# A change to a kernel

A Trainium2 kernel in raw Bass. Each change is traced through the code before it is run; then its result is given, and at the end why.

## The inputs

From the reference program:

~~~python
kernel_name = 'mk_seq_preln_d1_jaxref_r8_dae108'
_drawn_inputs = setup_inputs
def setup_inputs(seed: int=0):
    np.random.seed(seed)
    _w = jnp.asarray
    def _L0_attn_setup():
        import jax, jax.numpy as jnp
        import numpy as np
        HIDDEN = 512
        HEADS = 32
        D_K = HIDDEN // HEADS
        key = jax.random.key(seed)
        ks = jax.random.split(key, 5)
        scale = 1.0 / np.sqrt(HIDDEN)
        x = jax.random.normal(ks[0], (2, 256, HIDDEN), dtype=jnp.float32)
        w_q = jax.random.uniform(ks[1], (HIDDEN, HIDDEN), jnp.float32, -scale, scale)
        w_k = jax.random.uniform(ks[2], (HIDDEN, HIDDEN), jnp.float32, -scale, scale)
        w_v = jax.random.uniform(ks[3], (HIDDEN, HIDDEN), jnp.float32, -scale, scale)
        w_o = jax.random.uniform(ks[4], (HIDDEN, HIDDEN), jnp.float32, -scale, scale)
        return {'x': x, 'w_q': w_q, 'w_k': w_k, 'w_v': w_v, 'w_o': w_o}
    _L0_attn_in = _L0_attn_setup()
    def _L0_ffn_setup():
        import jax, jax.numpy as jnp
        import numpy as np
        H, F, E, K = (512, 800, 8, 2)
        B, S = (1, 64)
        key = jax.random.key(seed)
        k0, k1, k2, k3, k4 = jax.random.split(key, 5)
        x = jax.random.normal(k0, (B, S, H), dtype=jnp.float32)
        gate_w = jax.random.normal(k1, (E, H), dtype=jnp.float32) * 0.02
        w1 = jax.random.normal(k2, (E, F, H), dtype=jnp.float32) * 0.02
        w3 = jax.random.normal(k3, (E, F, H), dtype=jnp.float32) * 0.02
        w2 = jax.random.normal(k4, (E, H, F), dtype=jnp.float32) * 0.02
        return {'x': x, 'gate_w': gate_w, 'w1': w1, 'w2': w2, 'w3': w3}
    _L0_ffn_in = _L0_ffn_setup()
    _d = {'L0_attn_x': _L0_attn_in['x'], 'L0_attn_w_q': _L0_attn_in['w_q'], 'L0_attn_w_k': _L0_attn_in['w_k'], 'L0_attn_w_v': _L0_attn_in['w_v'], 'L0_attn_w_o': _L0_attn_in['w_o'], 'L0_ffn_gate_w': _L0_ffn_in['gate_w'], 'L0_ffn_w1': _L0_ffn_in['w1'], 'L0_ffn_w2': _L0_ffn_in['w2'], 'L0_ffn_w3': _L0_ffn_in['w3']}
    _x0 = _d['L0_attn_x']
    _d['L0_attn_x'] = jax.random.normal(jax.random.fold_in(jax.random.key(seed), 1), (2, 512, 512), dtype=_x0.dtype)
    del _x0
    return _d
def setup_inputs(seed=0):
    import zlib
    import numpy as np
    out = dict(_drawn_inputs(seed))
    spreads = {}
    factors = {'L0_attn_w_q': 5.831,
     'L0_attn_w_k': 4.907,
     'L0_attn_w_v': 3.023,
     'L0_attn_w_o': 3.0,
     'L0_ffn_gate_w': 3.956,
     'L0_ffn_w1': 3.502,
     'L0_ffn_w2': 3.421,
     'L0_ffn_w3': 3.413}
    for name, (base, spread) in spreads.items():
        noise = np.random.default_rng([zlib.crc32(name.encode()), seed]).standard_normal(out[name].shape)
        drawn = base * np.exp(spread * noise) if base else spread * noise
        out[name] = jnp.asarray(drawn.astype(out[name].dtype))
    for name, factor in factors.items():
        out[name] = (out[name] * factor).astype(out[name].dtype)
    return out
~~~

## The kernel

This version passes the check below. Parts that the changes do not touch are left out, as marked.

~~~python
import concourse.bass as bass
from concourse import mybir
from contextlib import ExitStack
P = 128
B, S, HID = 2, 512, 512
NH, D = 32, 16
T = B * S
NT = T // P
TPB = S // P
HC = HID // P
E, F, TOPK = 8, 800, 2
FC = -(-F // P)
FTAIL = F - (FC - 1) * P
STACK = 3 * FTAIL
GH = 4
NG = B * NH // GH
UNITS = 8
PROD = 3
ROWS = PROD * D
MROW = 64 + ROWS
RING = 3
ROW = 100
SUBS = 3
CAP = SUBS * ROW
MT = (T * TOPK - E) // CAP + E
LT = -(-T * TOPK // CAP)
NSUB = MT * SUBS
RANKS = 1024
UNIT = 2 * HC * P
TUNIT = 2 * HC * FTAIL
NU = FC
LOADS = ((0, 2), (2, 4), (4, NU))
W13 = (FC - 1) * UNIT + TUNIT
PARTS = 5
EPS = 1e-5
def moe_layer(nc: bass.Bass, x, wq, wk, wv, wo, gw, w13, w2, w2t, out):
    f32, f32r, bf16 = mybir.dt.float32, mybir.dt.float32r, mybir.dt.bfloat16
    i32, u32 = mybir.dt.int32, mybir.dt.uint32
    ALU, ACT, AX = mybir.AluOpType, mybir.ActivationFunctionType, mybir.AxisListType
    xn2_dram = nc.dram_tensor("xn2_rows", [T, HID], f32, kind="Internal").ap()
    ctx = ExitStack()
    with ctx:
        def sem(name):
            return ctx.enter_context(nc.semaphore(name))
        def sb(c, name, shape, dt=f32):
            return c.enter_context(nc.sbuf_tensor(name, shape, dt))
# ... lines 47 to 54 left out
        e_of = sb(ctx, "e_of", [P, NT, E])
        e_before = sb(ctx, "e_before", [P, E, E])
        tile_of = sb(ctx, "tile_of", [P, MT, E])
        sub_of = sb(ctx, "sub_of", [P, NSUB])
        full_at = sb(ctx, "full_at", [P, E, T // CAP + 1])
        row_of = sb(ctx, "row_of", [P, ROW])
        token_parts = sb(ctx, "token_parts", [P, 2, TOPK, NT])
        dump_1 = sb(ctx, "dump_1", [P, MT, SUBS])
        gw_sb = sb(ctx, "gw_sb", [P, HC, E])
        proj = ExitStack()
        q_hi = sb(proj, "q_hi", [P, NT, S], f32r)
        q_lo = sb(proj, "q_lo", [P, NT, S], f32r)
        k_hi = sb(proj, "k_hi", [P, NT, S], f32r)
        k_lo = sb(proj, "k_lo", [P, NT, S], f32r)
        o_all = q_hi[:, :, :].bitcast(f32)
        wo_sb = q_lo[:, 0:HC, :].bitcast(f32)
        w_raw = [t[:, HC:2 * HC, :].bitcast(f32) for t in (q_lo, k_lo, k_hi)]
        att = ExitStack()
        q_shape, k_shape = [P, 2, 4, S], [P, 4, S]
        q0 = sb(att, "q_stack0", q_shape, f32r)
        k0 = sb(att, "k_stack0", k_shape, f32r)
        v_ones = sb(att, "v_ones", [P, NT, NH, D, 2])
        sum_rec = sb(att, "sum_rec", [P, 2, GH * S // P])
        rec_row = sb(att, "rec_row", [P, S])
        pro = ExitStack()
        w_hi, w_lo = zip(*((sb(pro, f"w{n}_hi", [P, HC, HID], f32r), sb(pro, f"w{n}_lo", [P, HC, HID], f32r))
                           for n in "qkv"))
        pro.close()
        q1 = sb(att, "q_stack1", q_shape, f32r)
        k1 = sb(att, "k_stack1", k_shape, f32r)
        q2 = sb(att, "q_stack2", q_shape, f32r)
        k2 = sb(att, "k_stack2", k_shape, f32r)
        qs, ks = (q0, q1, q2), (k0, k1, k2)
        pro = ExitStack()
        x_sb = sb(pro, "x_sb", [P, NT, HID])
        xnT_hi = sb(pro, "xnT_hi", [P, HC, S], f32r)
        xnT_lo = sb(pro, "xnT_lo", [P, HC, S], f32r)
        pro.close()
        probs_t = sb(att, "probs_t", [P, 2, GH, S])
        o_raw = sb(att, "o_raw", [P, 2, S])
        rec_all = sb(att, "rec_all", [P, S])
        o_norm = sb(att, "o_norm", [P, 2, S])
        att.close()
        proj.close()
        w13_hi = sb(ctx, "w13_hi", [P, W13], f32r)
        w13_lo = sb(ctx, "w13_lo", [P, W13], f32r)
        w2_hi = sb(ctx, "w2_hi", [P, FC, HID], f32r)
        x1 = sb(ctx, "x1", [P, NT, HID])
        xn2 = sb(ctx, "xn2", [P, NT, HID])
        xn2T = k_lo[:, 0:4, :].bitcast(f32).rearrange("p a (c t) -> p a c t", c=HC)
        w13_sb = sb(ctx, "w13_sb", [P, W13])
# ... lines 106 to 162 left out
        ps4 = ctx.enter_context(nc.psum_tensor("ps4", [P, 4, 512], f32))
        ps2 = ctx.enter_context(nc.psum_tensor("ps2", [P, 2, 512], f32))
        ps_o = ctx.enter_context(nc.psum_tensor("ps_o", [P, 512], f32))
        ps_m = ctx.enter_context(nc.psum_tensor("ps_m", [P, 512], f32))
        banks = [ps4[:, i, :] for i in range(4)] + [ps2[:, i, :] for i in range(2)] + [ps_o[:, :], ps_m[:, :]]
        NB = len(banks)
        s_x = [sem(f"s_x{b}") for b in range(B)]
# ... lines 170 to 176 left out
        s_xn = sem("s_xn")
        s_job = sem("s_job")
        s_ja = sem("s_ja")
        s_jd = sem("s_jd")
        s_stack = [sem(f"s_stack{r}") for r in range(RING)]
        s_row = [sem(f"s_row{r}") for r in range(4)]
        s_ones = sem("s_ones")
        s_sn = sem("s_sn")
        s_mx = sem("s_mx")
        s_mt = sem("s_mt")
# ... lines 187 to 216 left out
        N_CONST = 13
        jobs = []
        for b in range(B):
            jobs += [("t", b, i) for i in range(TPB)]
            jobs += [(kind, b, i) for kind in "qk" for i in range(HC)]
            jobs += [("v", b, i) for i in range(TPB)]
        n_of = {j: n for n, j in enumerate(jobs)}
        a_count = [n + 1 for n in range(len(jobs))]
        d_count, c = [], 0
        for j in jobs:
            c += j[0] in "tqk"
            d_count.append(c)
        nj = len(jobs) // B
        bank_of = [n % NB for n in range(nj)] + [(0, 1, 2, 3, 6)[n % 5] for n in range(nj)]
        job_bank = [banks[k] for k in bank_of]
        early = [divmod(n, 4 * TPB) for n in range(8 * TPB)]
        between = [[early.pop(0) for _ in range(0 if n < TPB - 1 else 2 + n % 2) if early] for n in range(nj)]
        def job_read(eng, n):
            if jobs[n][0] in "tqk":
                eng.wait_ge(s_jd, d_count[n])
            eng.wait_ge(s_ja, a_count[n])
        def head_at(g, j):
            at = (g // 2) % RING
            return qs[at][:, j % 2, 2 * (g % 2) + j // 2, :], ks[at][:, 2 * (g % 2) + j // 2, :]
        def scores_at(u2):
            j, qt = divmod(u2, TPB)
            return j, qt, (j % 2) * 8 + (j // 2) * TPB + qt
        turns = []
        for s in range(-2, NG):
            turns += [(s + 2, u2) for u2 in range(2)]
            turns += [(s + 1, "maxima")] * (s + 1 >= 0)
            turns += [(s + 2, u2) for u2 in range(2, 4 * TPB)]
        turns = [t for t in turns if t[0] < NG]
        turns += [(t, "projection") for t in range(TPB)] + [(t, "router") for t in range(NT)]
        max_banks = [ps2[:, 0, :], ps2[:, 1, :], ps_m[:, :]]
        turn_of = {t: n for n, t in enumerate(turns)}
        def tiles_taken(eng):
            eng.wait_ge(s_slot, 1)
            return eng.value_load(more_i[0:1, 0:1], min_val=0, max_val=MT - LT) + LT
        def unit_at(u):
            return u * UNIT, UNIT if u < NU - 1 else TUNIT
        y_banks = (ps2[:, 0, :], ps2[:, 1, :], ps_o[:, :])
        def rows_bank(i, m):
            return (ps_m[:, :], ps2[:, 0, :], ps2[:, 1, :])[m] if isinstance(i, int) and i == 0 else ps_m[:, :]
        def max_bank(g, what):
            return max_banks[turn_of[g, what] % 3]
        def max_bank_free(eng, g, what):
            n = turn_of[g, what] - 3
            if n >= 0:
                before, what = turns[n]
                if what in ("maxima", "projection", "router"):
                    eng.wait_ge({"maxima": s_mr, "projection": s_res, "router": s_t2e}[what], before + 1)
                else:
                    eng.wait_ge(s_mx, before * 16 + what + 1)
        block = ctx.enter_context(nc.Block())
        @block.sync
        def _(sp):
            x_t = x.rearrange("(n p) h -> p n h", p=P)
            for half, done in ((0, s_x[0]), (1, s_x_more)):
                at = slice(half * TPB // 2, (half + 1) * TPB // 2)
                sp.dma_start(x_sb[:, at, :], x_t[:, at, :]).then_inc(done, 16)
            for to, w, done in zip(w_raw, (wq, wk, wv), s_w):
                sp.dma_start(to, w.rearrange("p (c e) -> p c e", c=HC)).then_inc(done, 16)
            sp.dma_start(x_sb[:, TPB:NT, :], x_t[:, TPB:NT, :]).then_inc(s_x[1], 16)
            sp.wait_ge(s_zero, 3)
            for m in range(SUBS):
                sp.dma_start(out[T + m * P:T + (m + 1) * P, :], rec_row[:, :]).then_inc(s_init, 16)
            def ready(pair):
                if pair != 1:
                    sp.wait_ge(s_ones, 2 * min(pair + 1, RING))
                if pair >= RING:
                    sp.wait_ge(s_st, UNITS * (2 * (pair - RING) + 2))
                sp.wait_ge(s_jd, d_count[n_of["k", pair // HC, pair % HC]])
            def stack(pair, pars, kinds):
                at = pair % RING
                for par in pars:
                    for part, (qsrc, ksrc) in enumerate(((q_hi, k_hi), (q_lo, k_hi), (q_hi, k_lo))):
                        dst = slice(64 * par + D * part, 64 * par + D * (part + 1))
                        for kind in kinds:
                            to, frm = (qs[at][dst, par, :, :], qsrc) if kind == "q" else (ks[at][dst, :, :], ksrc)
                            sp.dma_start(to.bitcast(f32),
                                         frm[64 * par:64 * par + 64, pair, :].bitcast(f32)).then_inc(s_stack[at], 16)
            for s in range(-4, NG + 2):
                g = s + 1
                if 0 <= g < NG:
                    sp.wait_ge(s_mr, g + 1)
                    for par in range(2):
                        sp.dma_start(qs[(g // 2) % RING][MROW:MROW + 1, par, 2 * (g % 2):2 * (g % 2) + 2, :].bitcast(f32)
                                     .rearrange("a p (t c) -> a (p t) c", c=P),
                                     max_rows[8 * par:8 * par + 8, g % 2, :].bitcast(f32)).then_inc(s_row[g % 4], 16)
                g = s - 2
                if 0 <= g < NG:
                    sp.wait_ge(s_rc, g + 1)
                    if g >= 1:
                        sp.wait_ge(s_sh, g)
                    sp.dma_start(rec_row[1:P:2 * D, :], sum_rec[:, g % 2, :]).then_inc(s_rb, 16)
                g = s - 1
                if 0 <= g < NG:
                    sp.wait_ge(s_or, g + 1)
                    if g >= 2:
                        sp.wait_ge(s_rb, 16 * (g - 1))
                    sp.dma_start(sum_rec[:, g % 2, :], o_raw[1:P:2 * D, g % 2, :]).then_inc(s_so[g % 2], 16)
                if s in (-4, -3) or s >= 0:
                    pair = (s + 4) // 2
                    if pair < NG // 2:
                        if s % 2 == 0:
                            ready(pair)
                        stack(pair, [s % 2], "qk")
                elif s == -2:
                    sp.wait_ge(s_ones, 3)
                    ready(1)
                    stack(1, range(2), "q")
                elif s == -1:
                    sp.wait_ge(s_ones, 4)
                    stack(1, range(2), "k")
                g = s - 2
                if g >= 0:
                    sp.wait_ge(s_on, g + 1)
                    sp.dma_start(o_all[64 * (g % 2):64 * (g % 2) + 64, g // 2, :],
                                 o_norm[0:P:2, g % 2, :]).then_inc(s_oc[g % 2], 16)
                if g == 8:
                    sp.dma_start(wo_sb, wo.rearrange("p (c e) -> p c e", c=HC)).then_inc(s_wo, 16)
                    sp.dma_start(gw_sb[:, :, :], gw.rearrange("p (c e) -> p c e", c=HC)).then_inc(s_gw, 16)
                if s in (NG - 2, NG - 1):
                    b = s - (NG - 2)
                    sp.wait_ge(s_st, UNITS * (NG - 2))
                    sp.dma_start(x1[:, b * TPB:(b + 1) * TPB, :], x_t[:, b * TPB:(b + 1) * TPB, :]).then_inc(s_x[b], 16)
            sp.wait_ge(s_pv, TPB * NG)
            sp.wait_ge(s_on, NG)
            def of_tile(i):
                return (sp.value_load(tile_i[0:1, bass.ds(i, 1)], min_val=0, max_val=E - 1),
                        sp.value_load(new_i[0:1, bass.ds(i, 1)], min_val=0, max_val=1))
            def load13(q, e, cond):
                u0, u1 = LOADS[q]
                at = slice(unit_at(u0)[0], sum(unit_at(u1 - 1)))
                sp.dma_start(w13_sb[:, at], w13[bass.ds(e, 1), :, at].rearrange("a p n -> (a p) n"),
                             cond=cond).then_inc(s_w13[q], 16)
            def load2(e, cond):
                sp.dma_start(w2_sb[:, 0:FC - 1, :].rearrange("p c f -> p (c f)"),
                             w2[bass.ds(e, 1), :, :].rearrange("a p n -> (a p) n"), cond=cond).then_inc(s_w2, 16)
                sp.dma_start(w2_sb[0:STACK, FC - 1, :],
                             w2t[bass.ds(e, 1), :, :].broadcast_to([3, FTAIL, HID]), cond=cond).then_inc(s_w2, 16)
            def ahead(i):
                e, new = of_tile(i)
                for q, (_, u1) in enumerate(LOADS):
                    sp.wait_ge(s_lo13, NU * (i - 1) + u1)
                    load13(q, e, new)
                for h in range(3):
                    sp.wait_ge(s_lo2[h], i)
                load2(e, new)
# ... lines 367 to 383 left out
            ahead(1)
            n = tiles_taken(sp)
            with sp.Fori(1, MT - 1) as i:
                with sp.If(i < n - 1):
                    ahead(i + 1)
        @block.gpsimd
        def _(pool):
            pool.memset(ident[:, :], 0.0).then_inc(s_zero, 1)
            pool.memset(before_b[:, :], 1.0).then_inc(s_zero, 1)
            pool.memset(rec_row[:, :], 0.0).then_inc(s_zero, 1)
            pool.wait_ge(s_zero, 3)
            pool.affine_select(out=ident[:, :], in_=ident[:, :], compare_op=ALU.not_equal, fill=1.0,
                               base=0, pattern=[[-1, P]], channel_multiplier=1).then_inc(s_const, 1)
            pool.affine_select(out=before_b[:, :], in_=before_b[:, :], compare_op=ALU.is_gt, fill=0.0,
                               base=0, pattern=[[1, P]], channel_multiplier=-1).then_inc(s_const, 1)
            pool.memset(ones_b[:, :], 1.0).then_inc(s_const, 1)
            pool.memset(v_ones[:, :, :, :, 1], 1.0).then_inc(s_const, 1)
            def prepare(r):
                pool.memset(qs[r][:, :, :, :].bitcast(f32), 0.0).then_inc(s_ones, 1)
                pool.memset(ks[r][:, :, :].bitcast(f32), 1.0).then_inc(s_ones, 1)
            prepare(0)
            pool.iota(e_of[:, :, :], pattern=[[0, NT], [1, E]], base=0, channel_multiplier=0,
                      allow_small_or_imprecise_dtypes=True).then_inc(s_const, 1)
            pool.iota(tile_of[:, :, :], pattern=[[1, MT], [0, E]], base=0, channel_multiplier=0,
                      allow_small_or_imprecise_dtypes=True).then_inc(s_const, 1)
            pool.iota(row_of[:, :], pattern=[[1, ROW]], base=0, channel_multiplier=0,
                      allow_small_or_imprecise_dtypes=True).then_inc(s_const, 1)
            pool.iota(sub_of[:, :], pattern=[[1, NSUB]], base=0, channel_multiplier=0,
                      allow_small_or_imprecise_dtypes=True).then_inc(s_const, 1)
            pool.iota(full_at[:, :, :], pattern=[[0, E], [CAP, T // CAP + 1]], base=0, channel_multiplier=0,
                      allow_small_or_imprecise_dtypes=True).then_inc(s_const, 1)
            pool.iota(token_parts[:, 0, :, :], pattern=[[0, TOPK], [P, NT]], base=0, channel_multiplier=0,
                      allow_small_or_imprecise_dtypes=True).then_inc(s_const, 1)
            pool.iota(token_parts[:, 1, :, :], pattern=[[0, TOPK], [0, NT]], base=1, channel_multiplier=1,
                      allow_small_or_imprecise_dtypes=True).then_inc(s_const, 1)
            pool.iota(dump_1[:, :, :], pattern=[[0, MT], [P, SUBS]], base=T + 1, channel_multiplier=1,
                      allow_small_or_imprecise_dtypes=True).then_inc(s_const, 1)
            pool.memset(e_before[:, :, :], 1.0).then_inc(s_zt, 1)
            pool.wait_ge(s_zt, 1)
            pool.affine_select(out=e_before[:, :, :], in_=e_before[:, :, :], compare_op=ALU.is_gt, fill=0.0,
                               base=0, pattern=[[1, E], [-1, E]], channel_multiplier=0).then_inc(s_const, 1)
            pool.wait_ge(s_job, n_of["q", 1, HC - 1] + 1)
            pool.memset(q1[:, :, :, :].bitcast(f32), 0.0).then_inc(s_ones, 1)
            pool.wait_ge(s_job, n_of["k", 1, HC - 1] + 1)
            pool.memset(k1[:, :, :].bitcast(f32), 1.0).then_inc(s_ones, 1)
            pool.wait_ge(s_job, len(jobs))
            prepare(2)
            for g in range(NG):
                pool.wait_ge(s_sh, g + 1)
                if g >= 2:
                    pool.wait_ge(s_oc[g % 2], 16 * (g // 2))
                pool.tensor_tensor(o_norm[:, g % 2, :], o_raw[:, g % 2, :], rec_all[:, :],
                                   ALU.mult).then_inc(s_on, 1)
            pool.wait_ge(s_pv, TPB * NG)
            pool.memset(w2_sb[:, FC - 1, :], 0.0).then_inc(s_tail, 1)
            def rows_in(i, count):
                pool.tensor_copy(from_now[0:ROW, :], from_row[0:ROW, bass.ds(SUBS * i, SUBS)]).then_inc(s_now, 1)
                pool.wait_ge(s_now, count)
                pool.tensor_tensor(carrier[:, SUBS:], dump_1[:, 0, 0:1], dump_1[:, 0, 0:1], ALU.add)
                for m in range(SUBS):
                    pool.indirect_dma_start(
                        out=xg[0:ROW, m, :], out_offset=None, in_=xn2_dram[:, :],
                        in_offset=bass.IndirectOffsetOnAxis(ap=from_now[0:ROW, m:m + 1], axis=0)).then_inc(s_xg[m], 16)
            def add_rows(i, count):
                pool.tensor_copy(to_now[0:ROW, :], to_row[0:ROW, bass.ds(SUBS * i, SUBS)]).then_inc(s_now, 1)
                pool.wait_ge(s_now, count)
                for m in range(SUBS):
                    pool.wait_ge(s_ye, SUBS * i + m + 1)
                    pool.tensor_tensor(carrier[:, m:m + 1], dump_1[:, 0, 0:1], dump_1[:, 0, 0:1], ALU.add)
                    pool.indirect_dma_start(
                        out=out[:, :], out_offset=bass.IndirectOffsetOnAxis(ap=to_now[0:ROW, m:m + 1], axis=0),
                        in_=y_sb[0:ROW, m, :], in_offset=None, compute_op=ALU.add).then_inc(s_add[m], 16)
            def added(i):
                for m in range(SUBS):
                    pool.wait_ge(s_add[m], 16 * i)
            def step(i, more=True):
                if more:
                    pool.wait_ge(s_xt, SUBS * (i + 1))
                    rows_in(i + 1, 2 * i + 2)
                if not (isinstance(i, int) and i == 0):
                    added(i)
                add_rows(i, 2 * i + (3 if more else 2))
            pool.wait_ge(s_where, 1)
            pool.wait_ge(s_rows, 16 * B)
# ... lines 468 to 478 left out
        def _(pe):
            pe.wait_ge(s_const, 1)
            def three(o, x_hi, x_lo, w_hi, w_lo, start, stop):
                pe.matmul(o, x_hi, w_hi, start=start, stop=False)
                pe.matmul(o, x_hi, w_lo, start=False, stop=False)
                return pe.matmul(o, x_lo, w_hi, start=False, stop=stop)
            def pv(g, kc):
                if not 0 <= g < NG:
                    return
                pe.wait_ge(s_ex, UNITS * g + 2 * (kc + 1))
                if kc == 0 and g >= 1:
                    pe.wait_ge(s_or, g)
                for j in range(GH):
                    last = pe.matmul(ps_o[32 * j:32 * j + 32, :],
                                     v_ones[:, (g // 8) * TPB + kc, (g % 8) * GH + j, :, :].rearrange("p d o -> p (d o)"),
                                     probs_t[:, kc % 2, j, :], start=(kc == 0), stop=(kc == TPB - 1),
                                     tile_position=(0, 32 * j))
                last.then_inc(s_pv, 1)
            def max_t(g):
                pe.wait_ge(s_mx, 16 * (g + 1))
                max_bank_free(pe, g, "maxima")
                pe.transpose(max_bank(g, "maxima")[0:4 * GH, 0:P], neg_max[:, g % 2, :], ident[:, :]).then_inc(s_mt, 1)
            def key_max(g, u2):
                if g >= NG:
                    return
                j, qt, _ = scores_at(u2)
                q, k = head_at(g, j)
                max_bank_free(pe, g, u2)
                pe.matmul(max_bank(g, u2), q[0:MROW, qt * P:(qt + 1) * P],
                          k[0:MROW, :], start=True, stop=True).then_inc(s_sn, 1)
            def scores(g, u):
                if not 0 <= g < NG:
                    return
                n = g * UNITS + u
                if n >= 2:
                    pe.wait_ge(s_ex, n - 1)
                kc, half = divmod(u, 2)
                for c in range(2):
                    q, k = head_at(g, 2 * half + c)
                    last = pe.matmul(ps4[:, 2 * (n % 2) + c, :], k[0:MROW + 1, kc * P:(kc + 1) * P],
                                     q[0:MROW + 1, :], start=True, stop=True)
                last.then_inc(s_st, 1)
            for n, (kind, b, i) in enumerate(jobs):
                before = [m for m in range(n) if bank_of[m] == bank_of[n]]
                if before:
                    job_read(pe, before[-1])
                o = job_bank[n]
                if kind == "t":
                    pe.wait_ge(s_xn, b * TPB + i + 1)
                    for c in range(HC):
                        last = pe.transpose(o[:, c * P:(c + 1) * P], x_sb[:, b * TPB + i, c * P:(c + 1) * P], ident[:, :])
                else:
                    which = "qkv".index(kind)
                    pe.wait_ge(s_wl, which + 1)
                    pe.wait_ge(s_jd, d_count[n_of[("t", b, TPB - 1)]])
                    at = slice(i * P, (i + 1) * P)
                    for c in range(HC):
                        x2 = [t[:, c, :] for t in (xnT_hi, xnT_lo)]
                        w2 = [t[which][:, c, :] for t in (w_hi, w_lo)]
                        if kind == "v":
                            last = three(o, *(t[:, at] for t in x2), *w2, c == 0, c == HC - 1)
                        else:
                            last = three(o, *(t[:, at] for t in w2), *x2, c == 0, c == HC - 1)
                last.then_inc(s_job, 1)
                if b == 1:
                    if between[n - nj] and (0, 0) == between[n - nj][0]:
                        pe.wait_ge(s_ja, a_count[nj - 1])
                        pe.wait_ge(s_jd, d_count[nj - 1])
                        pe.wait_ge(s_stack[0], 16 * 12)
                    for g, u2 in between[n - nj]:
                        if (g, u2) == (1, 2):
                            max_t(0)
                        key_max(g, u2)
            pe.wait_ge(s_const, N_CONST)
            pe.wait_ge(s_ja, a_count[-1])
            pe.wait_ge(s_jd, d_count[-1])
            def project(o, t, c0, c1):
                b, qt = divmod(t, TPB)
                for c in range(c0, c1):
                    last = pe.matmul(o, o_all[:, b * HC + c, qt * P:(qt + 1) * P], wo_sb[:, c, :],
                                     start=(c == 0), stop=(c == HC - 1))
                return last
            def packed(n):
                for r in range(2):
                    pe.wait_ge(s_oc[r], 16 * n // 2)
            def projection(t):
                pe.wait_ge(s_wo, 16)
                packed(NG // B)
                max_bank_free(pe, t, "projection")
                project(max_bank(t, "projection"), t, 0, HC).then_inc(s_op, 1)
            for s in range(0, NG + 1):
                ga = s + 2
                if ga < NG and ga % 2 == 0:
                    pe.wait_ge(s_stack[(ga // 2) % RING], 16 * 12 * (ga // 2 // RING + 1))
                if 0 <= s < NG:
                    pe.wait_ge(s_row[s % 4], 32 * (s // 4 + 1))
                for p in range(TPB):
                    key_max(ga, 4 * p)
                    key_max(ga, 4 * p + 1)
                    if p < 2:
                        pv(s - 1, p + 2)
                    else:
                        pv(s, p - 2)
                    if p == 0 and 0 <= s + 1 < NG:
# ... lines 583 to 593 left out
            for t in range(TPB, NT):
                project(ps4[:, t % TPB, :], t, 0, HC - 1)
            packed(NG)
            for t in range(TPB, NT):
                project(ps4[:, t % TPB, :], t, HC - 1, HC).then_inc(s_op, 1)
            pe.wait_ge(s_gw, 16)
            pe.wait_ge(s_or, NG)
            for b in range(B):
                tiles = range(b * TPB, (b + 1) * TPB)
                for t in tiles:
                    pe.wait_ge(s_xn2, t + 1)
                    max_bank_free(pe, t, "router")
                    o = max_bank(t, "router")
                    for c in range(HC):
                        last = pe.transpose(o[:, c * P:(c + 1) * P], xn2[:, t, c * P:(c + 1) * P], ident[:, :])
                    last.then_inc(s_t2, 1)
                for t in tiles:
                    pe.wait_ge(s_t2e, t + 1)
                    for c in range(HC):
                        last = pe.matmul(ps_o[:, t * E:(t + 1) * E], xn2T[:, t % TPB, c, :], gw_sb[:, c, :],
                                         start=(c == 0), stop=(c == HC - 1))
                    last.then_inc(s_lg, 1)
            pe.wait_ge(s_pick, 1)
            pk = picks[:, :, :].rearrange("p t e -> p (t e)")
            for d in range(1, NT):
                pe.matmul(ps_m[:, d * E:NT * E], ones_b[:, :], pk[:, 0:(NT - d) * E],
                          start=(d == 1), stop=False, skip_group_check=True)
            pe.matmul(ps_m[:, 0:NT * E], before_b[:, :], pk, start=False, stop=True, skip_group_check=True)
            for t in range(NT):
                last = pe.matmul(ps2[:, 0, 0:E], ones_b[:, :], pk[:, t * E:(t + 1) * E],
                                 start=(t == 0), stop=(t == NT - 1))
            last.then_inc(s_rank, 1)
            for k in range(TOPK):
                pe.wait_ge(s_hot, k + 1)
                for t in range(NT):
                    last = pe.matmul(ps4[0:ROW, 0, 0:PARTS * NSUB], row_hot[:, k, t, :],
                                     of_slot[:, k, t, :, :].rearrange("p a m -> p (a m)"),
                                     start=(k == 0 and t == 0), stop=(k == TOPK - 1 and t == NT - 1))
            last.then_inc(s_inv, 1)
            def rows_in(i, m):
                pe.wait_ge(s_xg[m], 16 * (i + 1))
                first = isinstance(i, int) and i == 0
                if not first:
                    pe.wait_ge(s_xl, SUBS * i + m)
                for c in range(HC):
                    last = pe.transpose(rows_bank(i, m)[:, c * ROW:(c + 1) * ROW], xg[0:ROW, m, c * P:(c + 1) * P],
                                        ident[0:ROW, 0:ROW])
                last.then_inc(s_xt, 1)
            def up(i):
                first = isinstance(i, int) and i == 0
                pe.wait_ge(s_xl, SUBS * (i + 1))
                for u in range(NU):
# ... lines 646 to 649 left out
                    wide = size // (2 * HC)
                    pair = 2 * (u % 2)
                    if u < NU - 1:
                        for half, done in ((0, s_ug), (1, s_up)):
                            if u >= 2:
                                pe.wait_ge((s_silu, s_act)[half], NU * i + u - 1)
                            for c in range(HC):
                                w = slice(at + (half * HC + c) * wide, at + (half * HC + c + 1) * wide)
                                last = three(ps4[:, pair + half, 0:CAP], w13_hi[:, w], w13_lo[:, w], xgT_hi[:, c, :],
                                             xgT_lo[:, c, :], c == 0, c == HC - 1)
                            last.then_inc(done, 1)
                    else:
                        pe.wait_ge(s_silu, NU * i + u - 1)
                        for c in range(HC):
                            w = slice(at + 2 * c * wide, at + 2 * (c + 1) * wide)
                            last = three(ps4[0:2 * wide, pair, 0:CAP], w13_hi[:, w], w13_lo[:, w], xgT_hi[:, c, :],
                                         xgT_lo[:, c, :], c == 0, c == HC - 1)
                        last.then_inc(s_up, 1)
            def down(i, m):
                first = isinstance(i, int) and i == 0
                if not first:
                    pe.wait_ge(s_ye, SUBS * (i - 1) + m + 1)
                rows = slice(m * ROW, (m + 1) * ROW)
                for c in range(FC):
                    if m == 0 and c in (0, FC // 2):
# ... lines 675 to 677 left out
                    if c < FC - 1:
                        three(y_banks[m][0:ROW, :], act_hi[:, c, rows], act_lo[:, c, rows], w2_hi[:, c, :],
                              w2_lo[:, c, :], c == 0, False)
                    else:
                        if m == 0:
                            pe.wait_ge(s_lo2[2], i + 1)
                        pe.matmul(y_banks[m][0:ROW, :], act_hi[0:STACK, c, rows], w2_hi[0:STACK, c, :],
                                  start=False, stop=True).then_inc(s_down, 1)
            def step(i, more=True):
                up(i)
                for m in range(SUBS):
                    if more:
                        rows_in(i + 1, m)
                    down(i, m)
# ... lines 692 to 700 left out
        def _(a):
            def root(n, t0):
                a.wait_ge(s_var, n)
                a.activation(rstd[:, t0:t0 + TPB], rstd[:, t0:t0 + TPB], ACT.Sqrt).then_inc(s_std, 1)
            def weights(which):
                a.wait_ge(s_w[which], 16)
                a.activation(w_hi[which][:, :, :], w_raw[which], ACT.Copy).then_inc(s_wh, 1)
            def maxima(g):
                a.wait_ge(s_mt, g + 1)
                if g >= 2:
                    a.wait_ge(s_row[(g - 2) % 4], 32 * ((g - 2) // 4 + 1))
                a.activation(max_rows[:, g % 2, :], max_bank(g, "maxima")[0:4 * GH, 0:P], ACT.Copy).then_inc(s_mr, 1)
            root(1, 0)
            weights(0)
            for n, (kind, b, i) in enumerate(jobs):
                o = job_bank[n]
                if (kind, b, i) == ("q", 0, 0):
                    weights(1)
                    weights(2)
                    root(2, TPB)
                a.wait_ge(s_job, n + 1)
                if kind == "t":
                    a.activation(xnT_hi[:, :, i * P:(i + 1) * P], o.rearrange("p (c t) -> p c t", c=HC),
                                 ACT.Copy).then_inc(s_ja, 1)
                elif kind == "v":
                    a.activation(v_ones[:, b * TPB + i, :, :, 0], o.rearrange("p (h d) -> p h d", d=D),
                                 ACT.Copy).then_inc(s_ja, 1)
                else:
                    hi = q_hi if kind == "q" else k_hi
                    a.activation(hi[:, b * HC + i, :], o, ACT.Copy).then_inc(s_ja, 1)
                if b == 1 and (1, 2) in between[n - nj]:
                    maxima(0)
            for s in range(0, NG + 1):
                for u in range(UNITS):
# ... lines 735 to 744 left out
                    if 0 <= s < NG:
                        n = s * UNITS + u
                        kc, half = divmod(u, 2)
                        m = s * TPB + kc
                        if m >= 2 and half == 0:
                            a.wait_ge(s_pv, m - 1)
                        a.wait_ge(s_st, n + 1)
                        a.activation(probs_t[:, kc % 2, 2 * half:2 * half + 2, :], ps4[:, 2 * (n % 2):2 * (n % 2) + 2, :],
                                     ACT.Exp, scale=D ** -0.5).then_inc(s_ex, 1)
            for t in range(NT):
# ... lines 755 to 763 left out
            def split13(i, u):
                first = isinstance(i, int) and i == 0
                a.wait_ge(s_w13[min(u // 2, len(LOADS) - 1)], 16 * (i + 2))
                if not first:
                    a.wait_ge(s_up, NU * (i - 1) + u + 1)
                at = slice(unit_at(u)[0], sum(unit_at(u)))
                a.activation(w13_hi[:, at], w13_sb[:, at], ACT.Copy).then_inc(s_hi13, 1)
            def split2(i, h):
                a.wait_ge(s_w2, 32 * (i + 2))
                if not (isinstance(i, int) and i == 0):
                    a.wait_ge(s_down, SUBS * i)
                c = slice(FC // 2, FC) if h else slice(0, FC // 2)
                a.activation(w2_hi[:, c, :], w2_sb[:, c, :], ACT.Copy).then_inc(s_hi2, 1)
            def silu(i, u):
# ... lines 778 to 790 left out
                else:
                    a.activation(gate[:, u % 2, :], ps4[:, 2 * (u % 2), 0:CAP], ACT.Silu).then_inc(s_silu, 1)
            def inner_hi(i, u):
                a.wait_ge(s_act, NU * i + u + 1)
                if not (isinstance(i, int) and i == 0):
                    a.wait_ge(s_down, SUBS * i)
                if u < NU - 1:
                    a.activation(act_hi[:, u, :], act[:, u % 2, :], ACT.Copy).then_inc(s_ah, 1)
                else:
                    at = slice(FTAIL, 2 * FTAIL)
                    a.activation(act_hi[0:FTAIL, u, :], act[at, u % 2, :], ACT.Copy)
                    a.activation(act_hi[at, u, :], act[at, u % 2, :], ACT.Copy).then_inc(s_ah, 1)
            def rows_hi(i, m):
                a.wait_ge(s_xt, SUBS * i + m + 1)
                if not (isinstance(i, int) and i == 0):
                    a.wait_ge(s_up, NU * i)
                a.activation(xgT_hi[:, :, m * ROW:(m + 1) * ROW],
                             rows_bank(i, m)[:, 0:HC * ROW].rearrange("p (c t) -> p c t", c=HC), ACT.Copy).then_inc(s_xh, 1)
            def y_out(i, m):
                a.wait_ge(s_down, SUBS * i + m + 1)
                if not (isinstance(i, int) and i == 0):
                    a.wait_ge(s_add[m], 16 * i)
                a.activation(y_sb[0:ROW, m, :], y_banks[m][0:ROW, :], ACT.Copy,
                             scale=inv[0:ROW, 1, bass.ds(SUBS * i + m, 1)]).then_inc(s_ye, 1)
            def step(i, more=True):
                for u in range(NU):
                    silu(i, u)
# ... lines 818 to 841 left out
        def _(v):
            chain, norms = [0], [0]
            def link(ins):
                chain[0] += 1
                ins.then_inc(s_dve, 1)
                v.wait_ge(s_dve, chain[0])
            def norm(src, dst, t0, n, done, half=None):
                for t in range(t0, t0 + n):
                    if half is not None and t == t0 + n // 2:
                        v.wait_ge(half, 16)
                    ins = v.bn_stats(stats[:, t, :], src[:, t, :])
                link(ins)
# ... lines 854 to 864 left out
            def weights(which):
                v.wait_ge(s_wh, which + 1)
                v.tensor_tensor(w_lo[which][:, :, :], w_raw[which], w_hi[which][:, :, :].bitcast(f32),
                                ALU.subtract).then_inc(s_wl, 1)
            def norm_x(b):
                v.wait_ge(s_x[b], 16)
                norm(x_sb, lambda t: x_sb[:, t, :], b * TPB, TPB, s_xn, None if b else s_x_more)
            def maximum(g, u2):
                _, _, col = scores_at(u2)
                v.wait_ge(s_sn, g * 16 + u2 + 1)
                v.tensor_reduce(neg_max[:, g % 2, col:col + 1], max_bank(g, u2), AX.X, ALU.max,
                                negate=True).then_inc(s_mx, 1)
            norm_x(0)
            weights(0)
# ... lines 879 to 896 left out
            def residual(t):
                v.wait_ge(s_x[t // TPB], 32)
                v.wait_ge(s_op, t + 1)
                o = max_bank(t, "projection") if t < TPB else ps4[:, t % TPB, :]
                v.tensor_tensor(x1[:, t, :], o, x1[:, t, :], ALU.add).then_inc(s_res, 1)
# ... lines 902 to 998 left out
            def split13(i, u):
                v.wait_ge(s_hi13, NU * i + u + 1)
                if not (isinstance(i, int) and i == 0):
                    v.wait_ge(s_up, NU * (i - 1) + u + 1)
                at = slice(unit_at(u)[0], sum(unit_at(u)))
                v.tensor_tensor(w13_lo[:, at], w13_sb[:, at], w13_hi[:, at].bitcast(f32),
                                ALU.subtract).then_inc(s_lo13, 1)
# ... lines 1006 to 1015 left out
            def split2(i, h):
                v.wait_ge(s_hi2, 2 * i + h + 1)
                if not (isinstance(i, int) and i == 0):
                    v.wait_ge(s_down, SUBS * i)
                c = slice(FC // 2, FC - 1) if h else slice(0, FC // 2)
                v.tensor_tensor(w2_lo[:, c, :], w2_sb[:, c, :], w2_hi[:, c, :].bitcast(f32),
                                ALU.subtract).then_inc(s_lo2[h], 1)
                if h:
                    at = slice(FTAIL, 2 * FTAIL)
                    v.tensor_tensor(w2_hi[at, FC - 1, :], w2_sb[at, FC - 1, :], w2_hi[at, FC - 1, :].bitcast(f32),
                                    ALU.subtract).then_inc(s_lo2[2], 1)
            def rows_lo(i, m):
                v.wait_ge(s_xh, SUBS * i + m + 1)
                if not (isinstance(i, int) and i == 0):
                    v.wait_ge(s_up, NU * i)
                at = slice(m * ROW, (m + 1) * ROW)
                v.tensor_tensor(xgT_lo[:, :, at], rows_bank(i, m)[:, 0:HC * ROW].rearrange("p (c t) -> p c t", c=HC),
                                xgT_hi[:, :, at].bitcast(f32), ALU.subtract).then_inc(s_xl, 1)
            def gated(i, u):
# ... lines 1035 to 1041 left out
                if u < NU - 1:
                    v.tensor_tensor(act[:, u % 2, :], gate[:, u % 2, :], ps4[:, pair + 1, 0:CAP], ALU.mult).then_inc(s_act, 1)
                else:
                    at = slice(FTAIL, 2 * FTAIL)
                    v.tensor_tensor(act[at, u % 2, :], gate[at, u % 2, :], ps4[at, pair, 0:CAP], ALU.mult).then_inc(s_act, 1)
            def inner_lo(i, u):
                v.wait_ge(s_ah, NU * i + u + 1)
                if not (isinstance(i, int) and i == 0):
                    v.wait_ge(s_down, SUBS * i)
                if u < NU - 1:
                    v.tensor_tensor(act_lo[:, u, :], act[:, u % 2, :], act_hi[:, u, :].bitcast(f32),
                                    ALU.subtract).then_inc(s_al, 1)
                else:
                    at = slice(FTAIL, 2 * FTAIL)
                    v.tensor_tensor(act_hi[2 * FTAIL:STACK, u, :], act[at, u % 2, :], act_hi[at, u, :].bitcast(f32),
                                    ALU.subtract).then_inc(s_al, 1)
            def step(i, more=True):
                for u in range(NU):
                    gated(i, u)
# ... lines 1061 to 1082 left out
def kernel(L0_attn_x, L0_attn_w_q, L0_attn_w_k, L0_attn_w_v, L0_attn_w_o,
# ... lines 1084 to 1087 left out
    def rows_first(w_t):
        r, n = w_t.shape
        return np.ascontiguousarray(w_t.reshape(r // P, P, n).transpose(1, 0, 2).reshape(P, -1))
# ... lines 1091 to 1113 left out
    args = [nc.dram_tensor(k, a.shape, mybir.dt.from_np(a.dtype), kind="ExternalInput").ap() for k, a in arrays.items()]
    args.append(nc.dram_tensor("out", (T + SUBS * P, HID), mybir.dt.float32, kind="ExternalOutput").ap())
# ... lines 1116 to 1119 left out
~~~

## The check

Each version is built for the chip and then run in the instruction-level simulator with its race detector on. The run must end, and the outputs must be finite and agree with the reference within bounds. A version can fail by a data race, a semaphore race, a deadlock, NaN or inf, wrong values, a read of memory that it has not written, or a refusal by the build. The simulator fills memory that was never written with NaN and refuses most reads of bytes that still belong to an earlier tile. The race detector takes semaphore waits and drains, with what follows from them, as order. Queue order serves between TensorE's matmuls and transposes, except in the row-tile case below; on another engine it does not order a compute instruction's write after an earlier compute instruction's read, whatever the distance. It also counts as data races, when nothing orders them, two engines on one PSUM bank and 32-partition quadrant, reads included; two matmuls from different row tiles of one tiling mode into one bank and quadrant; and two Pool instructions in which different Q7 cores both read or both write the same 16 partitions, the cores being counted from each operand's start partition. A wait on an engine's compute instruction covers its earlier compute instructions. Most reads of SBUF or PSUM bytes last written under another tensor's name are refused, padding included.

## Change 1, to the kernel above

~~~diff
--- before.py
+++ after.py
@@ -17,7 +17,7 @@
 UNITS = 8
 PROD = 3
 ROWS = PROD * D
-MROW = 64 + ROWS
+HALF = 64
 RING = 3
 ROW = 100
 SUBS = 3
@@ -70,7 +70,7 @@
         wo_sb = q_lo[:, 0:HC, :].bitcast(f32)
         w_raw = [t[:, HC:2 * HC, :].bitcast(f32) for t in (q_lo, k_lo, k_hi)]
         att = ExitStack()
-        q_shape, k_shape = [P, 2, 4, S], [P, 4, S]
+        q_shape, k_shape = [P, 4, S], [P, 4, S]
         q0 = sb(att, "q_stack0", q_shape, f32r)
         k0 = sb(att, "k_stack0", k_shape, f32r)
         v_ones = sb(att, "v_ones", [P, NT, NH, D, 2])
@@ -84,6 +84,7 @@
         k1 = sb(att, "k_stack1", k_shape, f32r)
         q2 = sb(att, "q_stack2", q_shape, f32r)
         k2 = sb(att, "k_stack2", k_shape, f32r)
+        sb(att, "past_w", [P, 2, 4, S])
         qs, ks = (q0, q1, q2), (k0, k1, k2)
         pro = ExitStack()
         x_sb = sb(pro, "x_sb", [P, NT, HID])
@@ -235,12 +236,13 @@
             if jobs[n][0] in "tqk":
                 eng.wait_ge(s_jd, d_count[n])
             eng.wait_ge(s_ja, a_count[n])
-        def head_at(g, j):
-            at = (g // 2) % RING
-            return qs[at][:, j % 2, 2 * (g % 2) + j // 2, :], ks[at][:, 2 * (g % 2) + j // 2, :]
+        def head_at(g, j, rows):
+            at, slot, row = (g // 2) % RING, 2 * (g % 2) + j // 2, HALF * (j % 2)
+            return [t[at][row:row + rows, slot, :] for t in (qs, ks)]
         def scores_at(u2):
-            j, qt = divmod(u2, TPB)
-            return j, qt, (j % 2) * 8 + (j // 2) * TPB + qt
+            pair, par = divmod(u2, 2)
+            slot, qt = divmod(pair, TPB)
+            return 2 * slot + par, qt, par * 2 * TPB + slot * TPB + qt
         turns = []
         for s in range(-2, NG):
             turns += [(s + 2, u2) for u2 in range(2)]
@@ -283,7 +285,7 @@
                 sp.dma_start(out[T + m * P:T + (m + 1) * P, :], rec_row[:, :]).then_inc(s_init, 16)
             def ready(pair):
                 if pair != 1:
-                    sp.wait_ge(s_ones, 2 * min(pair + 1, RING))
+                    sp.wait_ge(s_ones, min(pair + 1, RING))
                 if pair >= RING:
                     sp.wait_ge(s_st, UNITS * (2 * (pair - RING) + 2))
                 sp.wait_ge(s_jd, d_count[n_of["k", pair // HC, pair % HC]])
@@ -291,17 +293,18 @@
                 at = pair % RING
                 for par in pars:
                     for part, (qsrc, ksrc) in enumerate(((q_hi, k_hi), (q_lo, k_hi), (q_hi, k_lo))):
-                        dst = slice(64 * par + D * part, 64 * par + D * (part + 1))
+                        dst = slice(HALF * par + D * part, HALF * par + D * (part + 1))
                         for kind in kinds:
-                            to, frm = (qs[at][dst, par, :, :], qsrc) if kind == "q" else (ks[at][dst, :, :], ksrc)
-                            sp.dma_start(to.bitcast(f32),
-                                         frm[64 * par:64 * par + 64, pair, :].bitcast(f32)).then_inc(s_stack[at], 16)
+                            to, frm = (qs, qsrc) if kind == "q" else (ks, ksrc)
+                            sp.dma_start(to[at][dst, :, :].bitcast(f32),
+                                         frm[HALF * par:HALF * (par + 1), pair, :].bitcast(f32)).then_inc(s_stack[at], 16)
             for s in range(-4, NG + 2):
                 g = s + 1
                 if 0 <= g < NG:
                     sp.wait_ge(s_mr, g + 1)
                     for par in range(2):
-                        sp.dma_start(qs[(g // 2) % RING][MROW:MROW + 1, par, 2 * (g % 2):2 * (g % 2) + 2, :].bitcast(f32)
+                        row = HALF * par + ROWS
+                        sp.dma_start(qs[(g // 2) % RING][row:row + 1, 2 * (g % 2):2 * (g % 2) + 2, :].bitcast(f32)
                                      .rearrange("a p (t c) -> a (p t) c", c=P),
                                      max_rows[8 * par:8 * par + 8, g % 2, :].bitcast(f32)).then_inc(s_row[g % 4], 16)
                 g = s - 2
@@ -323,11 +326,10 @@
                             ready(pair)
                         stack(pair, [s % 2], "qk")
                 elif s == -2:
-                    sp.wait_ge(s_ones, 3)
+                    sp.wait_ge(s_ones, 2)
                     ready(1)
                     stack(1, range(2), "q")
                 elif s == -1:
-                    sp.wait_ge(s_ones, 4)
                     stack(1, range(2), "k")
                 g = s - 2
                 if g >= 0:
@@ -399,7 +401,6 @@
             pool.memset(ones_b[:, :], 1.0).then_inc(s_const, 1)
             pool.memset(v_ones[:, :, :, :, 1], 1.0).then_inc(s_const, 1)
             def prepare(r):
-                pool.memset(qs[r][:, :, :, :].bitcast(f32), 0.0).then_inc(s_ones, 1)
                 pool.memset(ks[r][:, :, :].bitcast(f32), 1.0).then_inc(s_ones, 1)
             prepare(0)
             pool.iota(e_of[:, :, :], pattern=[[0, NT], [1, E]], base=0, channel_multiplier=0,
@@ -423,9 +424,7 @@
             pool.affine_select(out=e_before[:, :, :], in_=e_before[:, :, :], compare_op=ALU.is_gt, fill=0.0,
                                base=0, pattern=[[1, E], [-1, E]], channel_multiplier=0).then_inc(s_const, 1)
             pool.wait_ge(s_job, n_of["q", 1, HC - 1] + 1)
-            pool.memset(q1[:, :, :, :].bitcast(f32), 0.0).then_inc(s_ones, 1)
-            pool.wait_ge(s_job, n_of["k", 1, HC - 1] + 1)
-            pool.memset(k1[:, :, :].bitcast(f32), 1.0).then_inc(s_ones, 1)
+            prepare(1)
             pool.wait_ge(s_job, len(jobs))
             prepare(2)
             for g in range(NG):
@@ -502,10 +501,9 @@
                 if g >= NG:
                     return
                 j, qt, _ = scores_at(u2)
-                q, k = head_at(g, j)
+                q, k = head_at(g, j, ROWS)
                 max_bank_free(pe, g, u2)
-                pe.matmul(max_bank(g, u2), q[0:MROW, qt * P:(qt + 1) * P],
-                          k[0:MROW, :], start=True, stop=True).then_inc(s_sn, 1)
+                pe.matmul(max_bank(g, u2), q[:, qt * P:(qt + 1) * P], k, start=True, stop=True).then_inc(s_sn, 1)
             def scores(g, u):
                 if not 0 <= g < NG:
                     return
@@ -514,9 +512,8 @@
                     pe.wait_ge(s_ex, n - 1)
                 kc, half = divmod(u, 2)
                 for c in range(2):
-                    q, k = head_at(g, 2 * half + c)
-                    last = pe.matmul(ps4[:, 2 * (n % 2) + c, :], k[0:MROW + 1, kc * P:(kc + 1) * P],
-                                     q[0:MROW + 1, :], start=True, stop=True)
+                    q, k = head_at(g, 2 * half + c, ROWS + 1)
+                    last = pe.matmul(ps4[:, 2 * (n % 2) + c, :], k[:, kc * P:(kc + 1) * P], q, start=True, stop=True)
                 last.then_inc(s_st, 1)
             for n, (kind, b, i) in enumerate(jobs):
                 before = [m for m in range(n) if bank_of[m] == bank_of[n]]
~~~

### Trace

1. The hunks in order.
 - Constants: `MROW` (112) goes, `HALF = 64` arrives; `ROWS` stays 48.
 - `q_shape` loses its parity axis: each q stack is 8 KiB per partition, was 16.
 - `past_w` adds 16 KiB after `k2`; nothing names it again.
 - `head_at` returns a row range starting at 0 or 64; `scores_at` makes parity the fastest index.
 - `ready`, `stack`, max-row DMA: new `s_ones` counts, destination rows 0/64 + 16·part, max rows 48 and 112.
 - s == -2 waits `s_ones` 2; the wait at s == -1 goes.
 - Pool: the q memsets go; `prepare(1)` replaces two memsets and one `s_job` wait.
 - `key_max` and `scores` contract 48 and 49 rows at partition 0 or 64.

2. Addresses, in KiB from the start of `q_hi`. The four projection tensors fill 0-64. Then q0 64-72, k0 72-80, `v_ones` 80-112, `sum_rec` and `rec_row` to about 114.1. The w tensors take 48 KiB from there to 162.1. Over them lie q1 (on wq hi), k1 (wq lo), q2 (wk hi), k2 (wk lo), then `past_w` (wv). 8·4 + 16 = 48, so `x_sb` begins exactly past the weights as before, and everything from k0 on sits 8 KiB lower. The total shrinks, so space is no issue.

3. Is k1's memset now too early, with the wait on job ("k",1,3) gone? Before, k1 lay on wk hi and needed that wait. Now it lies on wq lo, whose last reader is job ("q",1,3). `pool.wait_ge(s_job, n_of["q", 1, HC - 1] + 1)` stands in front of `prepare(1)`, and PE had already waited on `s_wl`, which covers Vector's write of wq lo and its read of wq hi. The DMA into q1 (wq hi) waits on `s_ones` 2, behind the same chain. q2 and k2 lie on wk and follow `s_job` ≥ `len(jobs)` through `s_ones` 3. All four overlays are ordered.

4. `s_ones` by hand: `prepare(0)` gives 1, `prepare(1)` 2, `prepare(2)` 3, all from Pool. `ready(0)` asks 1, s == -2 asks 2, `ready(2)` and later ask 3. At s == -1 the k1 DMAs run on the queue that already passed the wait for 2. Could it hang? At s == -2 SP waits for Pool, which waits for PE's batch 1 q jobs; those precede anything that needs q1. `between` touches only g 0 and 1, that is pair 0, and `s_stack[0]` still gets 2·3·2 = 12 DMAs of 16. At s == -1 SP waits on `s_mr` 1 first, produced by `maxima(0)` inside the job loop from pair 0. No cycle appears.

5. Does PE read q bytes nobody wrote, now that no memset covers q? Stack DMAs write rows 0-15, 16-31, 32-47 and 64-79, 80-95, 96-111, all four slots. `key_max` reads 48 rows from 0 or 64: exactly those. `scores` reads 49, adding row 48 or 112, which the max-row DMA writes for slots 2·(g%2) and the next one. PE waits `s_row[s % 4]` at 32·(s//4+1) before scores of g = s: two DMAs of 16. Rows 49-63 and 113-127 are never read. On k, row 48 and row 112 keep the memset's 1.0, since the stack DMAs end at 47 and 111. So the added product is 1 · (-max), as intended.

6. DMA shapes: destination `[dst, :, :]` is 16·4·512, source 64·512; the flat order is the same as with the old `[dst, par, :, :]`. The max row is 1·2·512, viewed as 8 rows of 128, against `max_rows[8*par:8*par+8]`. These match.

7. Index order. u2 = 0: pair 0, par 0, j 0, qt 0, col 0. u2 = 1: j 1, qt 0, col 8. u2 = 9: pair 4, par 1, slot 1, j 3, qt 0, col 12. u2 = 15: j 3, qt 3, col 15. Columns 0-15 occur once each, and col is still par·8 + slot·4 + qt. Both `maximum` and `key_max` call the same function, so bank, semaphore count and column agree. For `scores`, u = 3 gives half 1, c 1, j 3, slot 2·(g%2)+1, rows 64-112, and `probs_t` index 3. Correct.

8. The matmul now runs as two row tiles. Can both meet in one PSUM bank and quadrant? The Trainium skill's PSUM page says different row tiles may not access one bank at the same time. In `scores`, the bank is `2 * (n % 2) + c` and the row tile is c, so banks 0 and 2 always see tile 0 and banks 1 and 3 tile 64. In `key_max`, consecutive turns rotate over three banks; turns n and n-3 can be in different tiles. Before the reuse PE waits, in `max_bank_free`, on `s_mx` of turn n-3, Vector's increment after reading that matmul's result. An intervening `maxima` turn is guarded by `s_mr`. The first three turns each have their own bank, after job reads were waited for. That suspicion is answered by the wait.

9. Is a single increment on `last` in `scores` enough when the two tiles overlap? The tensor-engine page says matmuls start and complete in program order even when tiles run concurrently, so the second's completion covers the first.

10. Operand legality: 48 or 49 rows at partition 0 or 64 stay inside a 64-row half; both operands start at the same partition; 64 is an allowed row position. Output starts at partition 0, 512 fp32, one bank. No `tile_position` is passed, so it would have to follow from the operand starts; the printed lines do not show how the builder derives it.

11. Later tensors over the shifted attention area. `x1` is at 64-80, now q0 and k0 instead of q0 alone. Its DMAs wait `s_st` ≥ 8·14 = 112, scores through g = 13. Slot 0's last pair is 6, g 12 and 13; g 14 and 15 use slot 1. So k0 is free by the same wait, k reads included. `xn2` at 80-96 now covers `v_ones` tiles 0-3, all batch 0. The residual path that feeds it waits on `s_op`; `projection` follows `packed(8)`, by which time PV of g 0-7 is over.

12. `w13_sb` at 96-121 now covers `v_ones` tiles 4-7, all of `rec_row` and most of q1. Its printed loads follow `s_pv` ≥ 64 and `s_on` ≥ 16. Scores of g 15 precede the last PV in PE's order, freeing q1; `s_on` follows `s_sh` and the `rec_row` traffic behind it. Lines 106-162 and 367-383, which place the remaining tensors and start the first loads, are left out, so their new overlaps cannot be checked.

13. Ring reuse: pair 3 into slot 0 waits `s_st` ≥ 16, scores of g 0 and 1; pair 7 into slot 1 waits for 8·(2·4+2) = 80, through g = 9, pair 4. The old row 48 is overwritten only after those scores, since SP passes `ready` before the new max-row DMA.

14. Weighing: no printed line gives a failure. The riskiest access is PE's alternating row tiles into the three rotating maximum banks, closed by `eng.wait_ge(s_mx, before * 16 + what + 1)`; next is k1 over the query weights, closed by Pool's `s_job` wait. Remaining doubt lies in the hidden allocations and the implicit row position. The forecast is a pass.

Verdict before the run: it passes the check (chance of passing: 83 in 100).

### Result

The version passed the check. It also gave the right result on a Trainium2 chip.

## Why change 1 passed

A near version read memory that it had not written, or went out of bounds:

~~~text
RuntimeError: Attempt to read data for sbuf tensor x_sb (id: 42) accessed memory that's potentially conflicting with
  - wv_lo (line 46, 
~~~

From that version to this one:

~~~diff
--- before.py
+++ after.py
@@ -85,4 +85,5 @@
         q2 = sb(att, "q_stack2", q_shape, f32r)
         k2 = sb(att, "k_stack2", k_shape, f32r)
+        sb(att, "past_w", [P, 2, 4, S])
         qs, ks = (q0, q1, q2), (k0, k1, k2)
         pro = ExitStack()
~~~

The place that could most easily have broken is `x_sb`. It and the weight tensors are live together, but its address follows the stacks laid over the closed weight pool. `w_hi` and `w_lo` are six tensors of 4·512·4 bytes, 8 KiB each, 48 KiB in all. Before the change `q1`, `k1`, `q2`, `k2` took 16+8+16+8 = 48 KiB, so `x_sb` began just past them. With `q_shape, k_shape = [P, 4, S], [P, 4, S]` they take 32 KiB. The line `sb(att, "past_w", [P, 2, 4, S])` supplies the missing 16 KiB.

The near version lacks only that line. Its 16 KiB `x_sb` then falls on the v weights, `wv_hi` under token tiles 0-3 and `wv_lo` under tiles 4-7. Its message names `x_sb` and `wv_lo`, as this layout predicts. The message is cut off, so the instruction is not shown; the read is likely one of batch 1's tiles. The rule is the check's: most reads of bytes last written under another tensor's name are refused. The allocation order in the code decides the case.

The shorter contractions also hold: the stack DMAs write rows 0-47 and 64-111, the max-row DMA writes 48 and 112, and the key memset leaves 1.0 in the latter two. `key_max` and `scores` read nothing else.

The trace in hindsight. The forecast was right, and step 2 decided it: its sum 8·4 + 16 = 48 KiB places `x_sb` past the weights, which is what the near version loses. Step 2 is false where it says "everything from k0 on sits 8 KiB lower": `k1` and `q2` move 16 KiB lower and `k2` 24, while `x_sb` does move 8. The conclusion stands, because the step takes the overlays from the new order.

Step 14 ranks the rotating banks and `k1` as riskiest and leaves out the padding. Step 10 left the implicit row position open, and step 12 the overlaps in lines 106-162 and 367-383; the pass and the right result on the chip settle these for this version.

To carry over. When a change shrinks tensors laid over a closed pool, add up the bytes again and check that the next tensor, if it is live together with the old pool's contents, still starts past them; an allocation that nothing reads may be what keeps it there.
